# A change to a kernel

A Trainium2 kernel in raw Bass. Each change is traced through the code before it is run; then its result is given, and at the end why.

## The inputs

From the reference program:

~~~python
kernel_name = 'mk_seq_preln_d1_jaxref_r4_e9fa6a'
~~~

The reference program's inputs, by name, type and shape:

~~~text
L0_attn_x: float32 [2, 2048, 256]
L0_attn_Wq: float32 [256, 256]
L0_attn_bq: float32 [256]
L0_attn_Wk: float32 [256, 256]
L0_attn_bk: float32 [256]
L0_attn_Wv: float32 [256, 256]
L0_attn_bv: float32 [256]
L0_attn_Wo: float32 [256, 256]
L0_attn_bo: float32 [256]
L0_ffn_rW1: float32 [256, 512]
L0_ffn_rb1: float32 [512]
L0_ffn_rW2: float32 [512, 4]
L0_ffn_rb2: float32 [4]
L0_ffn_We1: float32 [4, 256, 1024]
L0_ffn_be1: float32 [4, 1024]
L0_ffn_We2: float32 [4, 1024, 256]
L0_ffn_be2: float32 [4, 256]
~~~

## The kernel

This version passes the check below. Parts that the changes do not touch are left out, as marked.

~~~python
from contextlib import ExitStack
import numpy as np
import concourse.bass as bass
from concourse import mybir
F32 = mybir.dt.float32
F32R = mybir.dt.float32r
BF16 = mybir.dt.bfloat16
ALU = mybir.AluOpType
ACT = mybir.ActivationFunctionType
AXIS = mybir.AxisListType
I32 = mybir.dt.int32
U32 = mybir.dt.uint32
P = 128
BATCH, SEQ, DIM = 2, 2048, 256
HEADS = 16
HD = DIM // HEADS
TOKENS = BATCH * SEQ
TILES = TOKENS // P
BT = 4
BLOCK = BT * P
BLOCKS = TOKENS // BLOCK
BPS = SEQ // BLOCK
ST = SEQ // P
KD = DIM // P
NHEADS = BATCH * HEADS
# ... lines 26 to 28 left out
JUMP, LOCAL_STRENGTH, WINDOW, EPS = 0.6, 0.4, 3, 1e-10
# ... lines 30 to 32 left out
STACK = HD * len(Q_ROWS)
# ... lines 34 to 39 left out
WIN = P + 2 * WINDOW
BAND = BT * WIN + 2 * WINDOW
LOOK = 21
SHIFT_AT = 12
QUAD = 32
# ... lines 45 to 50 left out
GATE_AT, ID_AT, ROW = DIM, DIM + EXPERTS, DIM + 8
CHUNK = 512
W_CHUNKS = 2 * DIM * HIDDEN // (P * CHUNK)
# ... lines 54 to 56 left out
def ds(start, size):
    return bass.ds(start, size)
# ... lines 59 to 69 left out
def load_stack(sp, dram, which, rows, stack, n, split, signal):
    for h in range(ROW_TILES):
        toks = slice(h * SPLIT, (h + 1) * SPLIT) if split else slice(0, SEQ)
        for j, c in enumerate(rows):
            row = h * ROW_TILE + j * HD
            sp.dma_start(stack[row:row + HD, :].bitcast(F32),
                         dram["qk_pieces"][which, ds(n, 1), :, c, toks].squeeze(0)).then_inc(signal, 16)
def load_max(sp, dram, q_stack, k_stack, n, signal):
    load_stack(sp, dram, 0, Q_ROWS, q_stack, n, False, signal)
    load_stack(sp, dram, 1, K_ROWS, k_stack, n, True, signal)
# ... lines 80 to 85 stand in the diff
    def sem(name):
        return ctx.enter_context(nc.semaphore(name))
    x_sb, v_sb, ident, max_q, max_k = (keep[n] for n in ("x", "v", "ident", "max_q0", "max_k0"))
    w = {"q": sb("w_q", [P, KD, DIM]), "k": sb("w_k", [P, KD, DIM]), "v": keep["w_v"]}
    bias_v, xnT = keep["bias_v"], keep["xnT"]
    bias_qk = sb("bias_qk", [P, 2, KD])
    half = sb("half", [P, BT])
    stats = [sb(f"stats{u}", [P, BT, 6]) for u in range(2)]
    mv = [sb(f"mv{u}", [P, BT, 2]) for u in range(2)]
    var = [sb(f"var{u}", [P, BT]) for u in range(2)]
    rstd = [sb(f"rstd{u}", [P, BT]) for u in range(2)]
    xn = [sb(f"xn{u}", [P, BT, DIM]) for u in range(2)]
    pieces = [sb(f"pieces{u}", [P, 2, KD, PIECES, BLOCK], F32R) for u in range(2)]
    psum = ctx.enter_context(nc.psum_tensor("psum_project", [P, 8, BLOCK], F32))
    ps_t = psum[:, 0:2, :]
    ps_qk = [psum[:, 4 + j, :] for j in range(2 * KD)]
    QK = 2 * KD
    ident_in, weights_in, pool_set = sem("ident_in"), sem("weights_in"), sem("pool_set")
    biases_in = keep["biases_in"]
    x_in = [sem(f"x_in{u}") for u in range(2)]
    stats_done, mv_done, var_ready, rstd_ready = sem("stats_done"), sem("mv_done"), sem("var_ready"), sem("rstd_ready")
    xn_ready, t_ready, xnT_ready = sem("xn_ready"), sem("t_ready"), keep["xnT_ready"]
    qk_ready, piece_hi, piece_lo = sem("qk_ready"), sem("piece_hi"), keep["piece_lo"]
    stored, first_stack = keep["stored"], keep["first_stack"]
    pairs = BLOCKS // 2
# ... lines 111 to 116 left out
    def _(sp):
        def load_x(n, u):
            sp.dma_start(x_sb[:, ds(n * BT, BT), :],
                         dram["x"].rearrange("(n p) f -> p n f", p=P)[:, ds(n * BT, BT), :]).then_inc(x_in[u], 16)
# ... lines 121 to 127 left out
        for dst, src in ((bias_qk[:, 0, :], dram["bq"]), (bias_qk[:, 1, :], dram["bk"]),
                         (bias_v[:], dram["bv"].rearrange("(o f) -> o f", o=1).partition_broadcast(P)),
                         (keep["jump"][:], dram["jump"])):
            sp.dma_start(dst, src).then_inc(biases_in, 16)
# ... lines 132 to 136 left out
        for seq in range(BATCH):
            with sp.Fori(seq * BPS // 2, (seq + 1) * BPS // 2) as i:
                for u in range(2):
                    n = 2 * i + u
                    for qk in range(2):
                        for m in range(KD):
                            sp.wait_ge(piece_lo, QK * n + 2 * qk + m + 1)
                            head = seq * HEADS + m * (HEADS // KD)
                            dst = dram["qk_pieces"][qk, head:head + HEADS // KD, :, :, ds((n % BPS) * BLOCK, BLOCK)]
                            sp.dma_start(dst.rearrange("h d c t -> (h d) c t"),
                                         pieces[u][:, qk, m, :, :].bitcast(F32)).then_inc(stored[u], 16)
            for u in range(2):
                sp.wait_ge(stored[u], 16 * QK * (seq + 1) * BPS // 2)
            if seq == 0:
                load_max(sp, dram, max_q, max_k, 0, first_stack)
# ... lines 152 to 159 stand in the diff
                pool.wait_ge(var_ready, 2 * i + u + 1)
                nc.gpsimd.tensor_tensor(rstd[u][:], var[u][:], half[:], ALU.pow).then_inc(rstd_ready, 1)
    @block.vector
    def _(dve):
        count = dve.alloc_register("project_count")
        def statistics(i, u):
            n = 2 * i + u
            wait_apart(dve, count, x_in[u], 16 * (i + 1), pool_set, 1)
            for t in range(BT):
                last = nc.vector.bn_stats(stats[u][:, t, :], x_sb[:, ds(n * BT + t, 1), :].squeeze(1))
            last.then_inc(stats_done, 1)
            wait_apart(dve, count, stats_done, n + 1, pool_set, 1)
# ... lines 172 to 176 left out
        def normalise(i, u):
# ... lines 178 to 181 left out
            for t in range(BT):
                last = nc.vector.tensor_scalar(xn[u][:, t, :], x_sb[:, ds(n * BT + t, 1), :].squeeze(1),
# ... lines 184 to 194 left out
        dve.wait_ge(pool_set, 1)
# ... lines 196 to 208 left out
    def _(act):
        def copy_T(n):
            act.wait_ge(t_ready, n + 1)
            nc.scalar.activation(xnT[:, ds(n, 1), :, :].squeeze(1), ps_t, ACT.Copy).then_inc(xnT_ready, 1)
# ... lines 213 to 227 left out
    def _(pe):
        def transposes(n, u):
# ... lines 230 to 232 left out
            for k in range(KD):
                for t in range(BT):
                    last = nc.tensor.transpose(ps_t[:, k, t * P:(t + 1) * P],
# ... lines 236 to 240 left out
        def body(i, first, last):
            for u in range(2):
                n = 2 * i + u
                pe.wait_ge(xnT_ready, n + 1)
                for qk in range(2):
                    if qk == 1 and not (last and u):
                        transposes(n + 1, 1 - u)
                    for m in range(KD):
# ... lines 249 to 251 left out
                        for k in range(KD):
                            done = nc.tensor.matmul(ps_qk[j], w["qk"[qk]][:, k, m * P:(m + 1) * P],
                                                    xnT[:, ds(n, 1), k, :].squeeze(1),
# ... lines 255 to 257 left out
def attend(nc, ctx, dram, keep, block):
    def sb(name, shape, dt=F32):
        return ctx.enter_context(nc.sbuf_tensor(name, shape, dt))
    def sem(name):
        return ctx.enter_context(nc.semaphore(name))
    x_sb, v_sb, o_sb, ident = (keep[n] for n in ("x", "v", "o", "ident"))
# ... lines 264 to 268 left out
    w_v, bias_v, xnT = keep["w_v"], keep["bias_v"], keep["xnT"]
    w_r1 = sb("w_r1", [P, KD, RHID])
    bias_o = sb("bias_o", [P, DIM])
    v_ones = [sb(f"v_ones{u}", [P, ST, QUAD]) for u in range(2)]
    probs = [sb(f"probs{c}", [P, SEQ]) for c in range(2)]
    heads_sb = sb("heads_sb", [P, BLOCK])
    heads_tok = sb("heads_tok", [P, BLOCK])
    part_max, neg_max, shift, shift_row = (keep[n] for n in ("part_max", "neg_max", "shift", "shift_row"))
    inv_sum = sb("inv_sum", [P, ST])
    w_raw = sb("w_raw", [P, CHUNK])
    w_pair = sb("w_pair", [P, 2, CHUNK], F32R)
    psum = ctx.enter_context(nc.psum_tensor("psum_attend", [P, 8, BLOCK], F32))
    ps_s = [psum[:, c, :] for c in range(3)]
    ps_o = psum[:, 3, :]
    ps_m = [psum[:, 4:6, :], psum[:, 6:8, :]]
    ps_tr = psum[:, 7, :]
    ps_shift = ps_s[2][0:PIECES * ST, 0:P]
    CH = BPS
    CHUNKS = (0, 2, 1, 3)
    RING = 3
    UNITS = CH * ST + 2
    HEADS_AT = 1
    def unit(n, kb, c, ends=False):
        after = (kb > HEADS_AT + 1) + (kb > SHIFT_AT + 1 and not ends)
# ... lines 293 to 297 left out
    def count_of(at):
        return at[0] + at[1] + 1
    def bank_of(at):
        return ps_s[at[1] % RING]
    SHIFT_DMAS = PIECES * ROW_TILES
    PARTS = 2
# ... lines 304 to 310 left out
        keep[n] for n in ("biases_in", "xnT_ready", "piece_lo", "stored", "first_stack"))
# ... lines 312 to 315 left out
    m_ready, m_read = sem("m_ready"), sem("m_read")
# ... lines 317 to 323 left out
    tok_used = sem("tok_used")
    pairs = NHEADS // 2
    PV_OPEN = 2
    SCORE_ONES = 2 * ROW_TILES
    POOL_SET = SCORE_ONES + 2
    VB = 2
    BANKS = VB * BLOCKS
    SHIFT_HALF = 2 * (ST + 1) + 1
    FIRST_SCORES = 2 * LOOK - CH
    V_AHEAD = 2
    def v_tiles_before(half):
# ... lines 335 to 342 stand in the diff
            for h in range(ROW_TILES):
                for c in range(PIECES):
                    row, first = h * ROW_TILE + STACK + c, c * ST + h * ST // ROW_TILES
                    sp.dma_start(score_q[u][row:row + 1, :].bitcast(F32).rearrange("o (t q) -> o t q", q=P),
                                 shift_row[first:first + ST // ROW_TILES, :].bitcast(F32)).then_inc(shift_in[u], 16)
        load_max(sp, dram, max_q[1], max_k[1], 1, max_in[1])
        sp.wait_ge(ones_set, SCORE_ONES)
        load_score(sp, dram, score_q[0], score_k[0], 0, score_in[0])
        load_score(sp, dram, score_q[1], score_k[1], 1, score_in[1])
        for dst, src in ((w_o[:], dram["woT"].rearrange("(k p) n -> p k n", p=P)),
                         (w_r1[:], dram["rW1"].rearrange("(k p) n -> p k n", p=P)),
                         (w_r2[:], dram["rW2"].rearrange("(k p) n -> p k n", p=P)),
                         (b_r1[:], dram["rb1"]),
                         (bias_o[:], dram["bo"].rearrange("(o f) -> o f", o=1).partition_broadcast(P))):
# ... lines 357 to 362 stand in the diff
            sp.wait_ge(w_lo, n + 1)
            sp.dma_start(dram["w_split"][ds(n, 1)].squeeze(0), w_pair[:].bitcast(F32)).then_inc(w_stored, 16)
        def pad_slots(n):
            sp.dma_start(dram["xs"][ds(n * SLOTS, SLOTS), :], dram["pads"]).then_inc(pads_in, 16)
        pad_slots(NHEADS)
        load_chunk(0)
        def body(i, last):
# ... lines 370 to 386 left out
    def _(pool):
# ... lines 388 to 391 left out
            for h in range(ROW_TILES):
                row = h * ROW_TILE
                nc.gpsimd.memset(score_k[u][row + QUAD:row + SROWS, :].bitcast(F32), 1.0).then_inc(ones_set, 1)
                pool.wait_ge(ones_set, ROW_TILES * u + h + 1)
        for u in range(2):
            nc.gpsimd.memset(v_ones[u][:], 1.0).then_inc(ones_set, 1)
            pool.wait_ge(ones_set, SCORE_ONES + u + 1)
# ... lines 399 to 405 stand in the diff
                pool.wait_ge(v_copied, VB * b + vb + 1)
                nc.gpsimd.tensor_tensor(v_tiles(b, vb), v_tiles(b, vb),
                                        bias_v[:].rearrange("p (o h d) -> p o h d", o=1, d=HD)
                                        .broadcast_to([P, 2, HEADS, HD]), ALU.add).then_inc(v_biased, 1)
        with pool.Fori(0, BPS) as b:
            add_bias(b)
        pool.wait_ge(v_biased, VB * BPS)
        stage(0, 0)
        pool.wait_ge(v_in, 1)
        stage(1, 1)
        with pool.Fori(BPS, BLOCKS) as b:
# ... lines 417 to 423 left out
        nc.gpsimd.tensor_tensor(x_sb[:], x_sb[:], bias_o[:].unsqueeze(1).broadcast_to([P, TILES, DIM]),
# ... lines 425 to 430 left out
            elif m > 1:
                pool.wait_ge(s_ready, count_of(shift_unit(m - 2)))
            nc.gpsimd.tensor_copy(shift[:, 0, :], neg_max[:]).then_inc(shift_hi, 1)
            pool.wait_ge(shift_hi, m + 1)
            nc.gpsimd.tensor_tensor(shift[:, 1, :], neg_max[:], shift[:, 0, :].bitcast(F32), ALU.subtract
                                    ).then_inc(shift_ready, 1)
        def normalise(n):
# ... lines 438 to 444 stand in the diff
            pool.wait_ge(w_in, 16 * (n + 1))
            pool.wait_ge(w_stored, 16 * (n + 1))
            nc.gpsimd.tensor_copy(w_pair[:, 0, :], w_raw[:]).then_inc(w_hi, 1)
            pool.wait_ge(w_hi, n + 1)
            nc.gpsimd.tensor_tensor(w_pair[:, 1, :], w_raw[:], w_pair[:, 0, :].bitcast(F32), ALU.subtract
                                    ).then_inc(w_lo, 1)
        pool.sem_inc(w_stored, 16)
        for n in range(NHEADS):
            split_chunk(n)
            normalise(n)
            if n + 1 < NHEADS:
                split_shift(n + 1)
            if n + 2 < NHEADS:
                pool.wait_ge(pv_done, ST * (n + 1) + PV_OPEN)
                pool.wait_ge(v_in, n + 2)
                stage(n + 2, n % 2)
        normalise(NHEADS)
    @block.vector
    def _(dve):
        def maxima(g, t):
            for p in range(2):
                dve.wait_ge(m_ready, 2 * g + p + 1)
                nc.vector.tensor_reduce(part_max[:, t, p:p + 1], ps_m[p].rearrange("q b f -> q (b f)"),
                                        axis=AXIS.X, op=ALU.max).then_inc(m_read, 1)
        def split_shift(m):
            dve.wait_ge(m_read, 2 * ST * (m + 1))
# ... lines 471 to 475 left out
        def invert(n):
            tok = heads_tok[:].rearrange("p (c b e) -> p c b e", c=BT, b=BPS)
            inv = inv_sum[:].rearrange("p (c b) -> p c b", c=BT)
            dve.wait_ge(exp_done, count_of(heads_unit(n)))
            nc.vector.reciprocal(inv, tok[:, :, :, HD]).then_inc(inv_ready, 1)
# ... lines 481 to 503 left out
        tok = heads_tok[:].rearrange("p (c b e) -> p c b e", c=BT, b=BPS)
        nc.vector.reciprocal(inv_sum[:].rearrange("p (c b) -> p c b", c=BT), tok[:, :, :, HD]).then_inc(inv_ready, 1)
    @block.scalar
    def _(act):
        act.sem_inc(pv_done, PV_OPEN)
        def exp(n, kb, c, ends):
            at, chunk = unit(n, kb, c, ends), CHUNKS[c]
            if c == 0:
                act.wait_ge(pv_done, ST * n + kb - 1 + PV_OPEN)
            act.wait_ge(s_ready, count_of(at))
            nc.scalar.activation(probs[kb % 2][:, chunk * BLOCK:(chunk + 1) * BLOCK], bank_of(at), ACT.Exp,
                                 scale=float(HD) ** -0.5).then_inc(exp_done, 1)
        def copy_shift(at):
            act.wait_ge(s_ready, count_of(at))
            nc.scalar.activation(shift_row[:], bank_of(at)[0:PIECES * ST, 0:P], ACT.Copy).then_inc(exp_done, 1)
        def copy_tok(n):
            if not isinstance(n, int) or n > 0:
                act.wait_ge(tok_used, n)
            act.wait_ge(s_ready, count_of(heads_unit(n)))
            nc.scalar.activation(heads_tok[:], bank_of(heads_unit(n)), ACT.Copy).then_inc(exp_done, 1)
        def copy_o(n):
            act.wait_ge(pv_done, ST * (n + 1) + PV_OPEN)
            nc.scalar.activation(heads_sb[:], ps_o, ACT.Copy).then_inc(o_copied, 1)
        def copy_v(b, vb):
            act.wait_ge(v_ready, VB * b + vb + 1)
            nc.scalar.activation(v_tiles(b, vb), ps_s[vb].rearrange("p (t h d) -> p t h d", t=2, d=HD), ACT.Copy
                                 ).then_inc(v_copied, 1)
        with act.Fori(0, BANKS_BEFORE_SHIFT // VB) as b:
            for vb in range(VB):
                copy_v(b, vb)
        for r in range(BANKS_BEFORE_SHIFT // VB * VB, BANKS):
            if r == BANKS_BEFORE_SHIFT:
                act.wait_ge(first_tr, 1)
                nc.scalar.activation(shift_row[:], ps_shift, ACT.Copy).then_inc(first_copied, 1)
# ... lines 538 to 559 left out
        act.wait_ge(tok_used, NHEADS)
        nc.scalar.activation(heads_tok[:], ps_tr, ACT.Copy).then_inc(last_copied, 1)
    @block.tensor
    def _(pe):
        count = pe.alloc_register("attend_count")
        def maxima(g, t, u, p):
            if not isinstance(g, int) or g > 0:
                pe.wait_ge(m_read, 2 * g + p - 1)
            for h in (1, 0):
                rows = slice(h * ROW_TILE, h * ROW_TILE + STACK)
                last = nc.tensor.matmul(ps_m[p][:, h, :], max_q[u][rows, t * P:(t + 1) * P],
                                        max_k[u][rows, p * BLOCK:(p + 1) * BLOCK], start=True, stop=True)
            last.then_inc(m_ready, 1)
        def wait_bank(at):
            if not isinstance(at[0], int) or at[0] + at[1] >= RING:
                pe.wait_ge(exp_done, at[0] + at[1] - RING + 1)
        def scores(n, kb, u, c, ends):
            at = unit(n, kb, c, ends)
            wait_bank(at)
            h, part = CHUNKS[c] // ROW_TILES, CHUNKS[c] % ROW_TILES
            rows = slice(h * ROW_TILE, h * ROW_TILE + SROWS)
            nc.tensor.matmul(bank_of(at), score_k[u][rows, kb * P:(kb + 1) * P],
                             score_q[u][rows, part * BLOCK:(part + 1) * BLOCK], start=True, stop=True
                             ).then_inc(s_ready, 1)
        def values(n, kb, u, part, ends):
# ... lines 585 to 588 left out
            at = part * BLOCK // PARTS
            for j in range(BPS):
                last = nc.tensor.matmul(ps_o[QUAD * j:QUAD * (j + 1), at:at + BLOCK // PARTS], v_ones[u][:, kb, :],
                                        probs[kb % 2][:, j * BLOCK + at:j * BLOCK + at + BLOCK // PARTS],
# ... lines 593 to 601 left out
        def project_v(r, t):
            b, vb = r // VB, r % VB
            if t == 0 and r >= VB:
                pe.wait_ge(v_copied, r - VB + 1)
            toks = slice((2 * vb + t) * P, (2 * vb + t + 1) * P)
            for k in range(KD):
                last = nc.tensor.matmul(ps_s[vb][:, t * DIM:(t + 1) * DIM], xnT[:, b, k, toks], w_v[:, k, :],
# ... lines 609 to 635 left out
        def body(i, last):
            for u in range(2):
# ... lines 638 to 640 left out
                for kb in range(ST):
# ... lines 642 to 663 left out
                        scores(*nxt, 3, ends)
                    values(n, kb, u, 1, ends)
                    if kb == HEADS_AT:
                        wait_bank(heads_unit(n))
                        pe.wait_ge(o_copied, n + 1)
                        transpose_heads(bank_of(heads_unit(n))).then_inc(s_ready, 1)
                    if kb == SHIFT_AT and not ends:
                        wait_bank(shift_unit(n))
# ... lines 672 to 679 stand in the diff
    def sem(name):
        return ctx.enter_context(nc.semaphore(name))
    x_sb, v_sb, o_sb, ident, jump = (keep[n] for n in ("x", "v", "o", "ident", "jump"))
# ... lines 683 to 693 stand in the diff
    var = sb("var_route", [P, BT])
    rstd = sb("rstd_route", [P, BT])
    xrow = [sb(f"xrow{u}", [P, BT, ROW]) for u in range(XROWS)]
    xT_hi, xT_lo = (sb(n, [P, KD, BLOCK], F32R) for n in ("route_xT_hi", "route_xT_lo"))
    rh = sb("rh", [P, MR, BLOCK])
    logitsT = sb("logitsT", [P, BLOCK])
    b_r2 = sb("b_r2", [P, EXPERTS])
    before = sb("before", [P, 2, EXPERTS, EXPERTS])
# ... lines 702 to 719 left out
    slot_at = [sb(f"slot_at{u}", [P, PER_TOKEN * BT], U32) for u in range(2)]
    count = sb("count", [P, EXPERTS])
    over = sb("over", [P, EXPERTS, STEPS])
    tiles_of = sb("tiles_of", [P, EXPERTS])
    earlier = sb("earlier", [P, EXPERTS, EXPERTS])
    first_tile = sb("first_tile", [P, EXPERTS])
    reached = sb("reached", [P, MOE_TILES, EXPERTS + 1])
    shift_of = sb("shift_of", [P, EXPERTS])
    by_expert = sb("by_expert", [P, MOE_TILES, EXPERTS])
# ... lines 729 to 743 stand in the diff
    xn_ready, t_ready, hi_ready, lo_ready = (sem(n) for n in ("route_xn", "route_t", "hi_ready", "lo_ready"))
    r_ready = [sem(f"r_ready{m}") for m in range(MR)]
    rh_ready = [sem(f"rh_ready{m}") for m in range(MR)]
    lg_ready, lg_copied, lg_tr, lg_read = (sem(n) for n in ("lg_ready", "lg_copied", "lg_tr", "lg_read"))
    gate_step, shifted, exp_ready, mask_ready = (sem(n) for n in ("gate_step", "shifted", "exp_ready", "mask_ready"))
    place_ready, place_read, slot_ready = sem("place_ready"), sem("place_read"), sem("slot_ready")
    CONSTS, SETS = 5, 1 + XROWS
    SCATTERS = PER_TOKEN * BT
    HALF = BLOCKS // BATCH
    scattered = [sem(f"scattered{u}") for u in range(2)]
    residual_out = [sem(f"residual_out{h}") for h in range(BATCH)]
    table_ready = sem("table_ready")
    LAG, PS_H, H, HALVES = 2, 2, 2, 4
# ... lines 757 to 759 left out
    ends = np.cumsum([0, BT * ROW, BT * ROW, SLOTS, SLOTS, MH + DIM, MH + DIM])
# ... lines 761 to 763 left out
    y = [x_sb[:, HALF * BT:HALF * BT + BT, :], attnT[:].rearrange("p k (a f) -> p (k a) f", f=DIM)]
    rows = [o_st, v_st]
    h_hi = [sb(f"h_hi{c}", [P, SLOTS], F32R)[:] for c in range(HALVES)]
    h_lo = [sb(f"h_lo{c}", [P, SLOTS], F32R)[:] for c in range(HALVES)]
    xT_hi0 = keep["w_end"][:, 0:KD * SLOTS].rearrange("p (k n) -> p k n", k=KD)
    xT = [(xT_hi0, sb("xT_lo0", [P, KD, SLOTS], F32R)[:]), (xT_hi[:], xT_lo[:])]
    gates = [sb(f"gates{u}", [P, BT, EXPERTS]) for u in range(2)]
    gate = [sb(f"gate{u}", [P, BT]) for u in range(2)]
    token = [sb(f"token{u}", [P, BT], U32) for u in range(2)]
    full = sb("full", [P, EXPERTS])
# ... lines 774 to 781 stand in the diff
    w2_in = [sem(f"w2_in{u}") for u in range(2)]
    x_tr, x_hi, x_lo = sem("x_tr"), sem("x_hi"), sem("x_lo")
    prepared, prep_step = sem("prepared"), sem("prep_step")
    h_ready, gelu_done, h_hi_ready, h_lo_ready, h_used = (
        sem(n) for n in ("h_ready", "gelu_done", "h_hi_ready", "h_lo_ready", "h_used"))
    y_read, y_gated, y_summed = (sem(n) for n in ("y_read", "y_gated", "y_summed"))
    gathered, out_stored = sem("gathered"), sem("out_stored")
    W1 = W_CHUNKS // 2
    ROUNDS = HALF // 2
    LAST_LOGITS, LAST_GATES, LAST_SLOTS, LATE_TABLE = 0, 1, 3, 4
    @block.sync
    def _(sp):
# ... lines 794 to 807 stand in the diff
                         (ids[:], dram["ids"]), (counting[:], dram["counting"])):
            sp.dma_start(dst, src).then_inc(consts_in, 16)
# ... lines 810 to 816 stand in the diff
                sp.wait_ge(residual_out[0], 16 * HALF)
                sp.wait_ge(table_ready, 1)
                for parity in range(2):
                    sp.wait_ge(scattered[parity], 16 * SCATTERS * ROUNDS)
            elif i == EARLY:
                sp.wait_ge(table_ready, 2)
                for parity in range(2):
# ... lines 824 to 829 left out
            sp.dma_start(xs[u], dram["xs"][ds(start, SLOTS), :].rearrange("(t p) f -> p t f", p=P)
# ... lines 831 to 833 left out
            sp.dma_start(w[u][:, 0:W1].bitcast(F32),
                         dram["w_split"][ds(expert * W_CHUNKS, W1)].rearrange("c p s f -> p c s f")
# ... lines 836 to 838 left out
            sp.dma_start(w[u][:, W1:].bitcast(F32),
                         dram["w_split"][ds(expert * W_CHUNKS + W1, W_CHUNKS - W1)].rearrange("c p s f -> p c s f")
# ... lines 841 to 844 left out
            sp.dma_start(biases[u], dram["be"][ds(expert, 1)].squeeze(0)).then_inc(biases_in[u], 16)
# ... lines 846 to 850 left out
    def _(pool):
# ... lines 852 to 858 left out
        def scatter(i):
            if i == 0:
                pool.wait_ge(keep["pads_in"], 16 * (NHEADS + 1))
            pool.wait_ge(slot_ready, i + 1)
            for c in range(PER_TOKEN):
                for t in range(BT):
                    at = slot_at[i % 2][:, c * BT + t:c * BT + t + 1]
                    nc.gpsimd.indirect_dma_start(dram["xs"], bass.IndirectOffsetOnAxis(ap=at, axis=0),
# ... lines 867 to 869 left out
            if i + 1 < BLOCKS:
                invert(i + 1)
            if i >= 2:
                scatter(i - 2)
        scatter(BLOCKS - 2)
        def gather_rows(i):
            u = i % 2
# ... lines 877 to 883 stand in the diff
                pool.wait_ge(residual_out[1], 16 * HALF)
            for t in range(BT):
                nc.gpsimd.indirect_dma_start(rows[u][:, t, :], None, dram["out"],
                                             bass.IndirectOffsetOnAxis(ap=token[u][:, t:t + 1], axis=0),
                                             bounds_check=TOKENS - 1, oob_is_err=False).then_inc(gathered, 16)
        def store_rows(i):
            u = i % 2
# ... lines 891 to 895 left out
                                             bounds_check=TOKENS - 1, oob_is_err=False).then_inc(out_stored, 16)
        gather_rows(0)
        scatter(BLOCKS - 1)
        store_rows(0)
        for i in range(1, MOE_TILES):
            gather_rows(i)
            store_rows(i)
# ... lines 903 to 922 stand in the diff
                if m == 0 and i > 0:
                    act.wait_ge(o_ready, i)
                nc.scalar.activation(attnT[:, m, :], ps_a[m], ACT.Copy).then_inc(a_copied[m], 1)
        def copy_hi(i):
            act.wait_ge(t_ready, i + 1)
            nc.scalar.activation(xT_hi[:], ps_t, ACT.Copy).then_inc(hi_ready, 1)
        def exponentials(i):
# ... lines 930 to 936 stand in the diff
        def split_x(i):
            act.wait_ge(x_tr, i + 1)
            if i == 1:
                act.wait_ge(r_ready[MR - 1], BLOCKS)
            if i >= 2:
                act.wait_ge(h_ready, MH * (i - 1))
            nc.scalar.activation(xT[i % 2][0], ps_x, ACT.Copy).then_inc(x_hi, 1)
        for i in range(BLOCKS):
# ... lines 945 to 947 left out
                act.wait_ge(r_ready[m], i + 1)
                nc.scalar.activation(rh[:, m, :], ps_r[m % 2], ACT.Gelu, bias=b_r1[:, m:m + 1]
                                     ).then_inc(rh_ready[m], 1)
            if i + 1 < BLOCKS:
                copy_hi(i + 1)
            act.wait_ge(lg_ready, i + 1)
            nc.scalar.activation(logitsT[:], ps_r[0], ACT.Copy).then_inc(lg_copied, 1)
# ... lines 955 to 961 stand in the diff
            act.wait_ge(h_ready, s + 1)
            if s < H:
                act.wait_ge(residual_out[0], 16 * HALF)
            else:
                act.wait_ge(h_lo_ready, s - H + 1)
            nc.scalar.activation(h[m % H], ps_h[m % PS_H], ACT.Gelu, bias=biases[i % 2][:, m:m + 1]
                                 ).then_inc(gelu_done, 1)
# ... lines 969 to 977 left out
    def _(dve):
# ... lines 979 to 1051 left out
        def sum_earlier(out, tiles):
            small(nc.vector.tensor_tensor(earlier[:], before[:, 1], tiles.unsqueeze(1).broadcast_to(pairwise), ALU.mult))
# ... lines 1054 to 1072 left out
        def normalise(i):
            tiles = slice(i * BT, (i + 1) * BT)
            row = xrow[i % XROWS]
            dve.wait_ge(o_ready, i + 1)
            nc.vector.tensor_tensor(x_sb[:, tiles, :].rearrange("p t f -> p (t f)"),
                                    ps_w.rearrange("p b f -> p (b f)"),
                                    x_sb[:, tiles, :].rearrange("p t f -> p (t f)"), ALU.add).then_inc(residual, 1)
# ... lines 1080 to 1093 left out
            nc.vector.tensor_copy(row[:, :, ID_AT], ids[:, tiles])
            dve.wait_ge(rstd_ready, i + 1)
            for t in range(BT):
                last = nc.vector.tensor_scalar(row[:, t, 0:DIM], x_sb[:, i * BT + t, :],
# ... lines 1098 to 1123 left out
        def add_bias(i):
# ... lines 1125 to 1130 left out
            nc.vector.tensor_tensor(y[u], ps_y[u].rearrange("p b (t f) -> p (b t) f", f=DIM),
                                    biases[u][:, MH:].unsqueeze(1).broadcast_to([P, BT, DIM]), ALU.add
                                    ).then_inc(y_read, 1)
        def weigh_rows(i):
# ... lines 1135 to 1137 left out
            nc.vector.tensor_tensor(y[u], y[u], gate[u][:].unsqueeze(2).broadcast_to([P, BT, DIM]), ALU.mult
# ... lines 1139 to 1145 left out
        for i in range(BLOCKS):
            dve.wait_ge(hi_ready, i + 1)
            nc.vector.tensor_tensor(xT_lo[:], ps_t, xT_hi[:].bitcast(F32), ALU.subtract).then_inc(lo_ready, 1)
# ... lines 1149 to 1181 left out
                elif m == LATE_TABLE:
                    list_late()
                if m == TURN + LAG and i + 1 < MOE_TILES:
                    prepare(i + 1)
        add_bias(MOE_TILES - 1)
        weigh_rows(MOE_TILES - 1)
        accumulate(MOE_TILES - 1)
    @block.tensor
# ... lines 1190 to 1214 stand in the diff
            if i > 0:
                pe.wait_ge(residual, i)
            for t in range(BT):
                for k in range(KD):
                    last = nc.tensor.matmul(ps_w[:, t // 2, (t % 2) * DIM:(t % 2 + 1) * DIM],
                                            attnT[:, k, t * P:(t + 1) * P], w_o[:, k, :],
                                            start=k == 0, stop=k == KD - 1)
            last.then_inc(o_ready, 1)
        def transposes(i):
# ... lines 1224 to 1226 left out
            for k in range(KD):
                for t in range(BT):
                    last = nc.tensor.transpose(ps_t[:, k, t * P:(t + 1) * P],
                                               xrow[i % XROWS][:, t, k * P:(k + 1) * P], ident[:])
            last.then_inc(t_ready, 1)
        def router(i):
            pe.wait_ge(lo_ready, i + 1)
            for m in range(MR):
# ... lines 1235 to 1240 left out
                feats = slice(m * P, (m + 1) * P)
                terms = [(w, xs, k) for w, xs in ((w_r1_hi, xT_hi), (w_r1_hi, xT_lo), (w_r1_lo, xT_hi))
                         for k in range(KD)]
                for n, (w, xs, k) in enumerate(terms):
                    last = nc.tensor.matmul(ps_r[m % 2], w[:, k, feats], xs[:, k, :],
# ... lines 1246 to 1259 left out
        def count_slots(i):
            pe.wait_ge(mask_ready, i + 1)
            pe.wait_ge(a_copied[0], min(i + 4, BLOCKS))
# ... lines 1263 to 1284 left out
        def hidden(i, m):
# ... lines 1286 to 1289 left out
            if s >= PS_H:
                pe.wait_ge(gelu_done, s - PS_H + 1)
            hi, lo = xT[u]
            at = (m % 4) * P
            terms = [(c, xx, k) for c, xx in ((0, hi), (0, lo), (1, hi)) for k in range(KD)]
            for j, (c, xx, k) in enumerate(terms):
                last = nc.tensor.matmul(ps_h[m % PS_H], w[u][:, 2 * k + m // 4, c, at:at + P], xx[:, k, :],
                                        start=j == 0, stop=j == len(terms) - 1)
            last.then_inc(h_ready, 1)
        def output(i, m):
# ... lines 1300 to 1308 left out
            pe.wait_ge(h_lo_ready, s + 1)
            chunk, at = W1 + m // 2, (m % 2) * DIM
            for t in range(BT):
                toks = slice(t * P, (t + 1) * P)
                for j, (hs, c) in enumerate(((h_hi, 0), (h_hi, 1), (h_lo, 0))):
                    last = nc.tensor.matmul(ps_y[u][:, t // 2, (t % 2) * DIM:(t % 2 + 1) * DIM],
                                            hs[m % HALVES][:, toks], w[u][:, chunk, c, at:at + DIM],
# ... lines 1316 to 1322 stand in the diff
            transposes(i)
            if i >= 1:
                router_logits(i - 1)
            if i >= 2:
                count_slots(i - 2)
            if i + 1 < BLOCKS:
                projection(i + 1)
            if i >= 1:
                transpose_logits(i - 1)
            if i + 2 < BLOCKS:
                heads(i + 2)
# ... lines 1334 to 1352 left out
def program(nc, dram):
    with ExitStack() as whole:
        def sb(name, shape, dt=F32):
            return whole.enter_context(nc.sbuf_tensor(name, shape, dt))
        def sem(name):
            return whole.enter_context(nc.semaphore(name))
        keep = {
            "x": sb("x_sb", [P, TILES, DIM]), "ident": sb("ident_sb", [P, P]), "jump": sb("jump_sb", [P, P]),
            "chosen": sb("chosen", [P, MOE_TILES, EXPERTS]), "table": sb("table", [P, 2, MOE_TILES], I32),
            "w_stored": sem("w_stored"), "pads_in": sem("pads_in"),
        }
        dram["qk_pieces"] = nc.dram_tensor("qk_pieces", (2, NHEADS, HD, PIECES, SEQ), F32, kind="Internal").ap()
        dram["w_split"] = nc.dram_tensor("w_split", (EXPERTS * W_CHUNKS, P, 2, CHUNK), F32, kind="Internal").ap()
        dram["xs"] = nc.dram_tensor("xs", (XS_ROWS, ROW), F32, kind="Internal").ap()
# ... lines 1367 to 1372 stand in the diff
            keep["w_r2"] = token_sb("w_r2", [P, MR, QUAD])
            keep["b_r1"] = token_sb("b_r1", [P, MR])
# ... lines 1375 to 1387 stand in the diff
                for n in ("biases_in", "xnT_ready", "piece_lo", "first_stack"):
                    keep[n] = sem(n)
                keep["stored"] = [sem(f"stored{u}") for u in range(2)]
                with nc.Block() as block:
                    for stage in (project, attend):
                        with ExitStack() as ctx:
                            stage(nc, ctx, dram, keep, block)
            keep["w"] = [token_sb(f"w{u}", [P, W_CHUNKS, 2, CHUNK], F32R) for u in range(2)]
            keep["w_end"] = token_sb("w_end", [P, NHEADS * (ST + 2) * HD + (NHEADS + 1) * ST * HD - 4 * W_CHUNKS * CHUNK], F32R)
            with nc.Block() as block, ExitStack() as ctx:
                route_and_experts(nc, ctx, dram, keep, block)
def local_band():
    q, t = np.arange(SEQ)[:, None], np.arange(SEQ)[None, :]
    d = (q - t).astype(np.float32)
    k = np.where(np.abs(d) <= WINDOW, np.exp(-d ** 2 / np.float32(2.0 * LOCAL_STRENGTH ** 2)), np.float32(0))
# ... lines 1403 to 1406 left out
    band = np.zeros((BPS, P, BAND), np.float32)
    for j in range(BPS):
        start = P + j * BLOCK
        for t in range(BT):
            key = start + t * P
            band[j, :, t * WIN:(t + 1) * WIN] = padded[key - WINDOW:key + P + WINDOW, key:key + P].T
        halo = band[j, :, BT * WIN:]
        halo[96:, 0:WINDOW] = padded[start:start + WINDOW, start - P:start].T[96:]
        end = start + BLOCK
        halo[:96, WINDOW:] = padded[end - WINDOW:end, end:end + P].T[:96]
    return band
def kernel(**inputs):
# ... lines 1419 to 1427 left out
    we2 = f["We2"].reshape(EXPERTS, MH * DIM // CHUNK, CHUNK // DIM, P, DIM).transpose(0, 1, 3, 2, 4)
    we = np.concatenate([we1.reshape(EXPERTS, -1, P, CHUNK), we2.reshape(EXPERTS, -1, P, CHUNK)], axis=1)
    be = np.zeros((EXPERTS, P, MH + DIM), np.float32)
# ... lines 1431 to 1439 left out
    arrays = {
        "x": a["x"].reshape(TOKENS, DIM),
# ... lines 1442 to 1447 left out
        "ident": eye, "jump": np.float32(JUMP) * eye, "band": local_band(),
# ... lines 1449 to 1452 left out
    dram = {n: nc.dram_tensor(f"in_{n}", v.shape, mybir.dt.from_np(v.dtype), kind="ExternalInput").ap()
            for n, v in arrays.items()}
    dram["out"] = nc.dram_tensor("out", (TOKENS, DIM), F32, kind="ExternalOutput").ap()
    program(nc, dram)
    r = run_bass_kernel_spmd(nc, [{f"in_{n}": v for n, v in arrays.items()}], core_ids=[0])
    return r.results[0]["out"].reshape(BATCH, SEQ, DIM)
~~~

## The check

Each version is built for the chip and then run in the instruction-level simulator with its race detector on. The run must end, and the outputs must be finite and agree with the reference within bounds. A version can fail by a data race, a semaphore race, a deadlock, NaN or inf, wrong values, a read of memory that it has not written, or a refusal by the build. The simulator fills memory that was never written with NaN and refuses most reads of bytes that still belong to an earlier tile.

## Change 1, to the kernel above

~~~diff
--- before.py
+++ after.py
@@ -80,6 +80,20 @@
 def load_score(sp, dram, q_stack, k_stack, n, signal):
     load_stack(sp, dram, 0, Q_ROWS, q_stack, n, True, signal)
     load_stack(sp, dram, 1, K_ROWS, k_stack, n, False, signal)
+def mix_heads(nc, keep, out, i, m):
+    b, kt = i // BPS, (i % BPS) * BT
+    band, o, v = keep["band"], *(keep[n].rearrange("p b t h d -> p b t (h d)")[:, b, :, m * P:(m + 1) * P] for n in "ov")
+    for t in range(BT):
+        nc.tensor.matmul(out[:, t * P:(t + 1) * P], o[:, kt + t, :], keep["jump"][:], start=t == 0, stop=False)
+    for t in range(BT):
+        q0, q1 = max(0, t * P - WINDOW), min(BLOCK, (t + 1) * P + WINDOW)
+        c0 = t * WIN + q0 - (t * P - WINDOW)
+        nc.tensor.matmul(out[:, q0:q1], v[:, kt + 1 + t, :], band[:, c0:c0 + q1 - q0],
+                         start=False, stop=False)
+    for at, q0, c0 in ((kt, 0, BT * WIN), (kt + BT + 1, BLOCK - WINDOW, BT * WIN + WINDOW)):
+        last = nc.tensor.matmul(out[:, q0:q0 + WINDOW], v[:, at, :], band[:, c0:c0 + WINDOW],
+                                start=False, stop=q0 > 0)
+    return last
 def project(nc, ctx, dram, keep, block):
     def sb(name, shape, dt=F32):
         return ctx.enter_context(nc.sbuf_tensor(name, shape, dt))
@@ -152,8 +166,8 @@
     @block.gpsimd
     def _(pool):
         nc.gpsimd.memset(half[:], -0.5).then_inc(pool_set, 1)
-        nc.gpsimd.memset(v_sb[:, :, 0, :], 0.0).then_inc(pool_set, 1)
-        nc.gpsimd.memset(v_sb[:, :, ST + 1, :], 0.0).then_inc(pool_set, 1)
+        nc.gpsimd.memset(v_sb[:, :, 0], 0.0).then_inc(pool_set, 1)
+        nc.gpsimd.memset(v_sb[:, :, ST + 1], 0.0).then_inc(pool_set, 1)
         pool.wait_ge(pool_set, 3)
         with pool.Fori(0, pairs) as i:
             for u in range(2):
@@ -335,8 +349,7 @@
         return V_AHEAD + half * (TILES - V_AHEAD) // (FIRST_SCORES - 1) if half < FIRST_SCORES else TILES
     BANKS_BEFORE_SHIFT = v_tiles_before(SHIFT_HALF) // 2
     def v_tiles(b, vb):
-        return v_sb[:, ds((b // BPS) * HEADS, HEADS), ds(1 + (b % BPS) * BT + 2 * vb, 2), :].rearrange(
-            "p h t d -> p t h d")
+        return v_sb[:, ds(b // BPS, 1), ds(1 + (b % BPS) * BT + 2 * vb, 2), :, :].squeeze(1)
     @block.sync
     def _(sp):
         def load_shift(u):
@@ -357,6 +370,7 @@
             sp.dma_start(dst, src).then_inc(route_in, 16)
         sp.wait_ge(first_copied, 1)
         load_shift(0)
+        sp.dma_start(keep["band"][:], dram["band"][0]).then_inc(keep["band_in"], 16)
         def load_chunk(n):
             sp.dma_start(w_raw[:], dram["we"][ds(n, 1)].squeeze(0)).then_inc(w_in, 16)
         def store_chunk(n):
@@ -399,7 +413,7 @@
         nc.gpsimd.memset(heads_sb[:], 1.0).then_inc(o_copied, 1)
         pool.wait_ge(o_copied, 1)
         def stage(n, u):
-            nc.gpsimd.tensor_copy(v_ones[u][:, :, 0:HD], v_sb[:, ds(n, 1), 1:ST + 1, :].squeeze(1)
+            nc.gpsimd.tensor_copy(v_ones[u][:, :, 0:HD], v_sb[:, n // HEADS, 1:ST + 1, n % HEADS, :]
                                   ).then_inc(v_in, 1)
         def add_bias(b):
             for vb in range(VB):
@@ -438,7 +452,8 @@
             tok = heads_tok[:].rearrange("p (c b e) -> p c b e", c=BT, b=BPS)
             inv = inv_sum[:].rearrange("p (c b) -> p c b", c=BT)
             pool.wait_ge(inv_ready, n + 1)
-            out = o_sb[:, n, :, :].rearrange("p (b c) d -> p c b d", c=BT)
+            out = o_sb[:, (n - 1) // HEADS, :, (n - 1) % HEADS, :] if n > 0 else keep["spare"]
+            out = out.rearrange("p (b c) d -> p c b d", c=BT)
             nc.gpsimd.tensor_tensor(out, tok[:, :, :, 0:HD], inv.unsqueeze(3).broadcast_to([P, BT, BPS, HD]),
                                     ALU.mult).then_inc(tok_used, 1)
         def split_chunk(n):
@@ -672,8 +687,13 @@
                         wait_apart(pe, count, shift_ready, n + 2, ones_set, POOL_SET)
                         transpose_shift(bank_of(shift_unit(n))[0:PIECES * ST, 0:P]).then_inc(s_ready, 1)
         twice(pe, pairs, body)
+        pe.wait_ge(keep["band_in"], 16)
+        pe.wait_ge(m_read, 2 * ST * NHEADS)
+        pe.wait_ge(tok_used, HEADS)
+        mix_heads(nc, keep, psum[:, 4, :], 0, 0).then_inc(keep["a_ready"][0], 1)
         pe.wait_ge(o_copied, NHEADS + 1)
         transpose_heads(ps_tr).then_inc(last_tr, 1)
+        mix_heads(nc, keep, psum[:, 5, :], 0, 1).then_inc(keep["a_ready"][1], 1)
 def route_and_experts(nc, ctx, dram, keep, block):
     def sb(name, shape, dt=F32):
         return ctx.enter_context(nc.sbuf_tensor(name, shape, dt))
@@ -683,11 +703,10 @@
     w_o, w_r1_hi, w_r1_lo, w_r2, b_r1 = (keep[n] for n in ("w_o", "w_r1_hi", "w_r1_lo", "w_r2", "b_r1"))
     chosen, table = keep["chosen"], keep["table"]
     XROWS = 4
-    band = sb("band", [P, BAND])
+    band = keep["band"]
     half = sb("half_route", [P, BT])
     o_st = sb("o_st", [P, BT, DIM])
     v_st = sb("v_st", [P, BT, DIM])
-    v_halo = sb("v_halo", [P, DIM])
     attnT = sb("attnT", [P, KD, BLOCK])
     stats = sb("stats_route", [P, BT, 6])
     mv = sb("mv_route", [P, BT, 2])
@@ -729,15 +748,14 @@
     start_of = sb("start_of", [P, MOE_TILES])
     expert_of = sb("expert_of", [P, MOE_TILES])
     psum = ctx.enter_context(nc.psum_tensor("psum_route", [P, 8, BLOCK], F32))
-    ps_a = [psum[:, 0, :], psum[:, 1, :]]
+    ps_a = [psum[:, 4, :], psum[:, 5, :]]
     ps_w = psum[:, 2:4, :]
-    ps_t = psum[:, 4:6, :]
+    ps_t = psum[:, 0:2, :]
     ps_r = [psum[:, 6, :], psum[:, 7, :]]
     CELLS = BT * EXPERTS
     ps_place, ps_total = ps_a[0][:, 0:CELLS], ps_a[0][:, CELLS:CELLS + EXPERTS]
     half_set, consts_in = sem("half_set"), sem("route_consts_in")
-    band_in, staged = sem("band_in"), sem("staged")
-    a_ready = [sem(f"a_ready{m}") for m in range(KD)]
+    band_in, a_ready = keep["band_in"], keep["a_ready"]
     a_copied = [sem(f"a_copied{m}") for m in range(KD)]
     o_ready, residual = sem("o_ready"), sem("residual")
     stat_step, var_ready, rstd_ready = sem("stat_step"), sem("route_var"), sem("route_rstd")
@@ -774,8 +792,8 @@
     first_full = sb("first_full", [P, EXPERTS])
     taken = sb("taken", [P, EXPERTS])
     ps_x = psum[:, 2:4, :]
-    ps_h = [psum[:, 4 + c, :] for c in range(PS_H)]
-    ps_y = [psum[:, 6:8, :], psum[:, 0:2, :]]
+    ps_h = [psum[:, c, :] for c in range(PS_H)]
+    ps_y = [psum[:, 6:8, :], psum[:, 4:6, :]]
     xs_in = [sem(f"xs_in{u}") for u in range(2)]
     biases_in = [sem(f"biases_in{u}") for u in range(2)]
     w1_in = [sem(f"w1_in{u}") for u in range(2)]
@@ -794,14 +812,12 @@
         def all_partitions(name, pattern):
             return dram[name].rearrange(pattern, o=1).partition_broadcast(P)
         def load_band(i):
-            if i > 0:
-                sp.wait_ge(a_ready[KD - 1], i)
+            sp.wait_ge(a_ready[KD - 1], i)
             sp.dma_start(band[:], dram["band"][i % BPS]).then_inc(band_in, 16)
         def store_residual(i):
             sp.wait_ge(residual, i + 1)
             sp.dma_start(dram["out"].rearrange("(n p) f -> p n f", p=P)[:, i * BT:(i + 1) * BT, :],
                          x_sb[:, i * BT:(i + 1) * BT, :]).then_inc(residual_out[i // HALF], 16)
-        load_band(0)
         for dst, src in ((b_r2[:], all_partitions("rb2", "(o e) -> o e")),
                          (before[:], all_partitions("before", "(o c) e j -> o c e j")),
                          (numbers[:], all_partitions("numbers", "(o n) -> o n")),
@@ -810,7 +826,7 @@
         for i in range(1, BLOCKS):
             load_band(i)
             store_residual(i - 1)
-        sp.wait_ge(staged, BLOCKS)
+        sp.wait_ge(a_ready[KD - 1], BLOCKS)
         def load_tile(i):
             u = i % 2
             if i == 0:
@@ -877,7 +893,6 @@
             pool.wait_ge(prepared, i + 1)
             if i == 0:
                 pool.wait_ge(residual_out[0], 16 * HALF)
-                pool.wait_ge(a_ready[KD - 1], BLOCKS)
             else:
                 pool.wait_ge(out_stored, 16 * BT * i)
             if i == EARLY:
@@ -903,20 +918,6 @@
         pool.wait_ge(out_stored, 16 * BT * MOE_TILES)
     @block.scalar
     def _(act):
-        def stage(i):
-            heads, kt = (i // BPS) * HEADS, (i % BPS) * BT
-            if i > 0:
-                act.wait_ge(a_ready[KD - 1], i)
-            def tiles(src, at, n):
-                return src[:, heads:heads + HEADS, at:at + n, :].rearrange("p h t d -> p t h d")
-            def to(dst):
-                return dst[:].rearrange("p t (h d) -> p t h d", d=HD)
-            nc.scalar.activation(to(o_st), tiles(o_sb[:, 1:NHEADS + 1], kt, BT), ACT.Copy)
-            nc.scalar.activation(to(v_st), tiles(v_sb, kt + 1, BT), ACT.Copy)
-            for p0, p1, at in ((0, 64, kt + BT + 1), (64, 96, kt + BT + 1), (96, P, kt)):
-                last = nc.scalar.activation(v_halo[p0:p1, :].rearrange("p (h d) -> p h d", d=HD),
-                                            v_sb[p0:p1, heads:heads + HEADS, at, :], ACT.Copy)
-            last.then_inc(staged, 1)
         def copy_heads(i):
             for m in range(KD):
                 act.wait_ge(a_ready[m], i + 1)
@@ -930,7 +931,6 @@
             act.wait_ge(shifted, i + 1)
             nc.scalar.activation(prob[:], below_top[:], ACT.Exp).then_inc(exp_ready, 1)
         for i in range(3):
-            stage(i)
             copy_heads(i)
             if i == 1:
                 copy_hi(0)
@@ -955,7 +955,6 @@
             if i >= 1:
                 exponentials(i - 1)
             if i + 3 < BLOCKS:
-                stage(i + 3)
                 copy_heads(i + 3)
         def gelu(i, m):
             s = MH * i + m
@@ -1190,25 +1189,11 @@
     def _(pe):
         def heads(i):
             pe.wait_ge(band_in, 16 * (i + 1))
-            pe.wait_ge(staged, i + 1)
             if i >= 4:
                 pe.wait_ge(place_read, i - 3)
             for m in range(KD):
-                if i > 0:
-                    pe.wait_ge(a_copied[m], i)
-                feats = slice(m * P, (m + 1) * P)
-                for t in range(BT):
-                    nc.tensor.matmul(ps_a[m][:, t * P:(t + 1) * P], o_st[:, t, feats], jump[:],
-                                     start=t == 0, stop=False)
-                for t in range(BT):
-                    q0, q1 = max(0, t * P - WINDOW), min(BLOCK, (t + 1) * P + WINDOW)
-                    c0 = t * WIN + q0 - (t * P - WINDOW)
-                    nc.tensor.matmul(ps_a[m][:, q0:q1], v_st[:, t, feats], band[:, c0:c0 + q1 - q0],
-                                     start=False, stop=False)
-                for q0, c0 in ((0, BT * WIN), (BLOCK - WINDOW, BT * WIN + WINDOW)):
-                    last = nc.tensor.matmul(ps_a[m][:, q0:q0 + WINDOW], v_halo[:, feats], band[:, c0:c0 + WINDOW],
-                                            start=False, stop=q0 > 0)
-                last.then_inc(a_ready[m], 1)
+                pe.wait_ge(a_copied[m], i)
+                mix_heads(nc, keep, ps_a[m], i, m).then_inc(a_ready[m], 1)
         def projection(i):
             for m in range(KD):
                 pe.wait_ge(a_copied[m], i + 1)
@@ -1316,7 +1301,6 @@
                                             start=m == 0 and j == 0 and t % 2 == 0,
                                             stop=m == MH - 1 and j == 2 and t % 2 == 1)
             last.then_inc(h_used, 1)
-        heads(0)
         projection(0)
         heads(1)
         for i in range(BLOCKS):
@@ -1367,6 +1351,8 @@
         with ExitStack() as tokens:
             def token_sb(name, shape, dt=F32):
                 return tokens.enter_context(nc.sbuf_tensor(name, shape, dt))
+            keep["band"] = token_sb("band", [P, BAND])
+            keep["band_in"], keep["a_ready"] = sem("band_in"), [sem(f"a_ready{m}") for m in range(KD)]
             keep["w_o"] = token_sb("w_o", [P, KD, DIM])
             for n in ("w_r1_hi", "w_r1_lo"):
                 keep[n] = token_sb(n, [P, KD, RHID], F32R)
@@ -1375,13 +1361,14 @@
             with ExitStack() as heads:
                 def head_sb(name, shape, dt=F32):
                     return heads.enter_context(nc.sbuf_tensor(name, shape, dt))
-                keep["v"] = head_sb("v_sb", [P, NHEADS, ST + 2, HD])
-                keep["o"] = head_sb("o_sb", [P, NHEADS + 1, ST, HD])
+                keep["v"] = head_sb("v_sb", [P, BATCH, ST + 2, HEADS, HD])[:]
+                keep["o"] = head_sb("o_sb", [P, BATCH, ST, HEADS, HD])[:]
+                keep["spare"] = head_sb("spare", [P, ST, HD])[:]
                 for n, toks in (("max_q0", SEQ), ("max_k0", SPLIT)):
                     keep[n] = head_sb(n, [STACK_ROWS, toks], F32R)
                 keep["w_v"] = head_sb("w_v", [P, KD, DIM])
                 keep["bias_v"] = head_sb("bias_v", [P, DIM])
-                keep["xnT"] = keep["o"][:, 1:NHEADS + 1].rearrange("p (b k h) t d -> p b k (h t d)", b=BLOCKS, k=KD)
+                keep["xnT"] = keep["o"].rearrange("p s (b k t) h d -> p (s b) k (t h d)", b=BPS, k=KD)
                 for n, shape, dt in (("part_max", [P, ST, 2], F32), ("neg_max", [P, ST], F32),
                                      ("shift", [P, PIECES, ST], F32R), ("shift_row", [PIECES * ST, P], F32R)):
                     keep[n] = head_sb(n, shape, dt)
~~~

### Trace

1. The hunks, in order.
- `mix_heads`: new PE helper. It reads `keep["o"]`, `keep["v"]`, `keep["jump"]`, `keep["band"]` and writes one PSUM bank.
- project pool: the two pad memsets of `v_sb` are reindexed.
- `v_tiles`: new slicing for layout [P, BATCH, ST+2, HEADS, HD].
- attend sync: band 0 DMA, `band_in` +16.
- `stage` (pool): reindexed read of `v_sb`.
- `normalise` (pool): writes o by (sequence, head), or `spare` for n=0.
- attend PE tail: three waits and two mixes, into banks 4 and 5, incrementing `a_ready`.
- route: `band` comes from keep and `v_halo` goes. Banks 0,1 and 4,5 are exchanged. `staged`, ACT `stage` and `heads(0)` are removed, and two waits are altered.
- program: `band`, `band_in`, `a_ready` join keep; v and o get new shapes; `spare` is added; `xnT` gets a new view.

2. Shapes. HD=16, HEADS=16, ST=16, BPS=4. The xnT view splits 16 tiles into b=4, k=2, t=2, so `(t h d)` = 2*16*16 = 512 = BLOCK. Block stride is 1024 elements and sequence stride 4096 = 4*1024, so `(s b)` merges. `v_tiles` gives [P,2,16,16], which equals the PSUM view `p (t h d)` with t=2 and the broadcast bias `[P, 2, HEADS, HD]`. `stage` gives [P,16,16] with a Python integer n, as its loop is `for n in range(NHEADS)`. The normalise output is [P,16,16] split into c=4, b=4. Both memsets cover [P,2,16,16]. All are plain GpSimd or ACT operands in SBUF, or PSUM for ACT; the xnT view is read by PE too.

3. Does head-major writing into o destroy xnT too early? Formerly `normalise(1)` touched 256 contiguous elements. Now it touches every tile of sequence 0, hence xnT blocks 0 to 3. The last readers are the `project_v` matmuls. Each V bank goes v_ready, then `copy_v`, then v_copied, and pool's `add_bias` waits `pool.wait_ge(v_copied, VB * b + vb + 1)`. Both `Fori` loops of `add_bias`, through BLOCKS, precede `for n in range(NHEADS)` on the pool queue. So all 16 banks were read before any normalise. Head 16 onwards writes only sequence 1, which is equally finished.

4. `normalise(0)` writes `spare`, which nothing reads. `normalise(n)` writes head n-1, so n=32 writes head 31: sequence 1, head 15. Every o byte is written once per head.

5. Is `pe.wait_ge(tok_used, HEADS)` short by one? `normalise(n)` brings tok_used to n+1. Sixteen covers n=0..15, that is heads 0..14. Block 0 with m=0 reads features 0..127, heads 0..7: covered. With m=1 it reads heads 8..15, and head 15 needs tok_used 17. The second mix follows `pe.wait_ge(o_copied, NHEADS + 1)`. `copy_tok(31)` waits `act.wait_ge(tok_used, n)`, and its later exp_done is needed by PE through `wait_bank` (`exp_done, at[0] + at[1] - RING + 1`) for the units after kb=1 of n=31. So PE has already inherited tok_used 31 from ACT. The literal 16 is loose but the chain is complete.

6. Other operands of the early mix. v: the bias add on pool is followed by `pool.wait_ge(v_biased, VB * BPS)`, then stage and `v_in`. PE's wait on v_in is left out, but `v_ones` needs it. Tiles 1..5 of sequence 0 are all biased by then; tile 0 is the memset pad, ordered by `pool.wait_ge(pool_set, 3)`. jump: its DMA in project increments `biases_in` as the fourth of five. Any reader of `bias_v` must wait for 80, since the DMAs may finish in any order; the exact attend wait is in left-out lines. Given 80, the jump load is inherited through v_biased and v_in. Band: `pe.wait_ge(keep["band_in"], 16)` follows a DMA into a buffer no earlier stage uses.

7. PSUM at the tail. Bank 4 and bank 5 are `ps_m[0]`, read by DVE. m_read grows by 2 per (head, tile), so it ends at 2*16*32 = 1024 = `2 * ST * NHEADS`, the value waited for. ACT at that time reads bank 3 (`copy_o`) and bank 7 (`ps_tr`). No bank is shared by two engines. The first matmul in each bank has `start=t == 0`; the PSUM page of the Trainium skill says that clears the bits of the whole bank, so the t=1..3 writes overwrite, and the v and halo matmuls add. Each bank has one open group, and the transpose between them uses bank 7.

8. Halo arithmetic. Formerly one mixed tile carried rows 0..95 of the next tile and 96..127 of the previous one. Now `v[:, kt]` meets columns BT*WIN..+3, nonzero only from `halo[96:, 0:WINDOW]`. `v[:, kt+BT+1]` meets the next three, nonzero only below 96. The unused rows multiply zeros of `np.zeros` by finite v. Last block: kt=12, at=17=ST+1, the zero pad. The sums are equal.

9. Crossing the Block. `copy_heads(0)` waits a_ready[0] and a_ready[1] at 1 and reads banks 4,5 through `psum_route`. Those bytes were written under `psum_attend`. Is this a read of foreign bytes? Both tensors are [P,8,BLOCK] and occupy all eight banks, so the addresses coincide and the bytes hold the mixes. The old ACT `stage` already read o and v after their stack closed, but for PSUM under a second name the printed lines do not prove how the simulator tracks ownership. This stays the main residual risk. Data order is supplied by a_ready itself.

10. Route banks. ps_a 4,5; ps_w 2,3; ps_t 0,1; ps_r 6,7; ps_h 0,1; ps_y 6,7 and 4,5; ps_x 2,3. This is exactly the old map with 0,1 and 4,5 exchanged, including `ps_place` inside ps_a[0], so every former reuse wait guards the same pairing.

11. Route counts. a_ready[1] starts at 1. `load_band(1)` waits 1, loads, and band_in becomes 32. `heads(1)` waits 32 and `a_copied[m]` 1. Middle: `heads(4)` waits band_in 80, place_read 1, a_copied 4. Last: `heads(7)` waits 128, place_read 4, a_copied 7, and takes a_ready to 8 = BLOCKS. PE order makes a_ready[1] cover the m=0 reads of band. No cycle appears: `store_residual(0)` precedes `load_band(2)` and needs `projection(0)`, which needs `copy_heads(0)`.

12. Do the weight loads overwrite o or v? `w` and `w_end` overlay them: 16384 + 1280 = 17664 words, equal to v 9216 + o 8192 + spare 256. PE now reads o and v until `heads(7)`, and `sp.wait_ge(a_ready[KD-1], BLOCKS)` holds the loads until then. ACT's write of `xT_hi0` follows x_tr, hence an xs load issued after that wait.

13. Removed waits. ACT's a_ready wait in `stage(i)` is repeated by `copy_heads(i-1)`. Pool's a_ready wait protected `o_st`/`v_st`, which PE no longer reads; gather is now their first use.

14. Space. o plus spare equals the old o. Attend gains band, 542*4 = 2168 bytes. Left-out constants prevent an exact total; with MR=4, an assumption, the buffers live in attend come to about 207,000 of about 212,800 bytes. Route loses the 1024 bytes of v_halo.

15. Weighing. No certain fault was found. The riskiest new access is the second mix reading head 15, closed by `act.wait_ge(tok_used, n)` and the exp_done waits of PE; next is the PSUM handover, ordered by `act.wait_ge(a_ready[m], i + 1)`. The forecast is that the version should pass.

Verdict before the run: it passes the check (chance of passing: 83 in 100).

### Result

The version read memory that it had not written, or went out of bounds.

~~~text
RuntimeError: Attempt to read data for psum tensor psum_route (id: 3) accessed memory that's potentially conflicting with
  - psum_attend (line 294, 
~~~

## Trying a fix

Step 9 found it: route's `psum_route` (id 3) reads the mixes written as `psum_attend`, beside whose name the cut message puts line 294. One PSUM tensor must live across both stages; as `psum_project` also fills all eight banks, all three stages have to share it.

~~~diff
--- before.py
+++ after.py
@@ -111,5 +111,5 @@
     xn = [sb(f"xn{u}", [P, BT, DIM]) for u in range(2)]
     pieces = [sb(f"pieces{u}", [P, 2, KD, PIECES, BLOCK], F32R) for u in range(2)]
-    psum = ctx.enter_context(nc.psum_tensor("psum_project", [P, 8, BLOCK], F32))
+    psum = keep["psum"]
     ps_t = psum[:, 0:2, :]
     ps_qk = [psum[:, 4 + j, :] for j in range(2 * KD)]
@@ -292,5 +292,5 @@
     w_raw = sb("w_raw", [P, CHUNK])
     w_pair = sb("w_pair", [P, 2, CHUNK], F32R)
-    psum = ctx.enter_context(nc.psum_tensor("psum_attend", [P, 8, BLOCK], F32))
+    psum = keep["psum"]
     ps_s = [psum[:, c, :] for c in range(3)]
     ps_o = psum[:, 3, :]
@@ -748,5 +748,5 @@
     start_of = sb("start_of", [P, MOE_TILES])
     expert_of = sb("expert_of", [P, MOE_TILES])
-    psum = ctx.enter_context(nc.psum_tensor("psum_route", [P, 8, BLOCK], F32))
+    psum = keep["psum"]
     ps_a = [psum[:, 4, :], psum[:, 5, :]]
     ps_w = psum[:, 2:4, :]
@@ -1345,4 +1345,5 @@
             "chosen": sb("chosen", [P, MOE_TILES, EXPERTS]), "table": sb("table", [P, 2, MOE_TILES], I32),
             "w_stored": sem("w_stored"), "pads_in": sem("pads_in"),
+            "psum": whole.enter_context(nc.psum_tensor("psum_all", [P, 8, BLOCK], F32)),
         }
         dram["qk_pieces"] = nc.dram_tensor("qk_pieces", (2, NHEADS, HD, PIECES, SEQ), F32, kind="Internal").ap()
~~~

The mixes and `copy_heads(0)` now name the same tensor, so the read finds its own bytes, ordered by `a_ready`. The tensor takes the eight banks once, at the addresses the three had, and no bank index or count moves. The remaining risk is a later fault that the early stop hid, in the route waits or the reads of `o` and `v`; the printed counts show none. Chance of passing: 86 in 100.

The patched version passed the check.

The run confirms the repair in the simulator; the patched version was not run on a chip. It removes the ownership conflict that the check refused: one allocation now lives through write and read, with the same banks and order and no part of the change given up. The instructions, PSUM addresses and waits are the same as before the patch, so it only quiets the check and changes nothing that a chip would do. "all three stages have to share it" is too strong: a tensor allocated after the `ExitStack` of `project` closes could, by the printed lines, serve `attend` and route alone, untested.

## Why change 1 failed

The check's own text decides: most reads of bytes that still belong to an earlier tile are refused, and this read is one of them. Before the change `heads(0)` wrote `ps_a` in the route stage, so ACT read what its own tensor had written.

A chip would not be harmed by this read: both tensors fill PSUM, so the banks coincide, `a_ready` orders the pair, and the PSUM page of the Trainium skill says that nothing resets PSUM data within a process.

The trace in hindsight. Step 9 went wrong. It reached the exact place, asked "Is this a read of foreign bytes?", and left it as "the main residual risk" because "the printed lines do not prove how the simulator tracks ownership". The check's text answers that. With `heads(0)` deleted, no write through the route tensor precedes the read.

Step 9 rightly set the old `stage` apart: that read `o_sb` and `v_sb` through the same tensors that wrote them. Step 15 then ranked the handover below the second mix and was content that it is "ordered by `act.wait_ge(a_ready[m], i + 1)`", a wait which orders the data but does not change which tensor owns the bytes.

Step 5 holds. The order in which ACT issues `copy_tok(31)` and the exponentials after it is in left-out lines; the passing run, with the race detector on, agrees with it.

To carry over. When a change puts a write and its reader into different stages, check that both use the same allocated tensor: a semaphore and equal addresses do not satisfy a checker that refuses most reads of bytes belonging to an earlier tile.
